# A change to a kernel

A Trainium2 kernel in raw Bass. Each change is traced through the code before it is run; then its result is given, and at the end why.

## The inputs

The reference program's inputs, by name, type and shape:

~~~text
x: float32 [3125, 256]
src: int32 [53125]
dst: int32 [53125]
edge_weight: float32 [53125]
L1_gnn_W_heads: float32 [8, 64, 256]
L1_gnn_b_heads: float32 [8, 64]
L1_gnn_a_heads: float32 [8, 128]
L1_gnn_g_heads: float32 [8, 64]
L1_gnn_beta_heads: float32 [8, 64]
L1_gnn_W_out: float32 [256, 512]
L1_gnn_b_out: float32 [256]
L1_gnn_a_out: float32 [512]
L1_gnn_g_out: float32 [256]
L1_gnn_beta_out: float32 [256]
~~~

## The kernel

This version passes the check below. Parts that the changes do not touch are left out, as marked.

~~~python
import concourse.bass as bass
from concourse import mybir
from contextlib import ExitStack
F32 = mybir.dt.float32
I32 = mybir.dt.int32
BF16 = mybir.dt.bfloat16
FP16 = mybir.dt.float16
U16 = mybir.dt.uint16
ALU = mybir.AluOpType
ACT = mybir.ActivationFunctionType
AX = mybir.AxisListType
P = 128
N = 3125
C = 256
HALF = C // 2
E = 53125
HEADS, D = 8, 64
HD = HEADS * D
T = -(-N // P)
LAST = N - (T - 1) * P
COLS = 420
# ... lines 22 to 25 left out
CHUNKS = GROUPS * GP
QUAD = 4
QUADS = CHUNKS // QUAD
# ... lines 29 to 32 left out
W1 = HD + HEADS
W2 = C + 1
BATCH = 10
BATCHES = COLS // BATCH
ACT_COLS = 4
CUT = (0, 14 * SLOTS, CHUNKS)
WIDEST = max(CUT[1], CHUNKS - CUT[1])
SPREAD = 52
RING = 2
# ... lines 42 to 50 left out
FIRST = next(q for q in range(QUADS) if tiles_done(2 * q + 2))
BLOCKS = [range(tiles_done(2 * q), tiles_done(2 * q + 2)) for q in range(FIRST, QUADS)]
# ... lines 53 to 56 left out
def build(nc, x, src, dst, edge_weight, W_heads, b_heads, a_heads, g_heads, beta_heads,
          W_out, b_out, a_out, g_out, beta_out, out):
    ctx = ExitStack()
    with ctx:
        def sb(name, shape, dt=F32):
            return ctx.enter_context(nc.sbuf_tensor(name, shape, dt))
        def sem(name):
            return ctx.enter_context(nc.semaphore(name))
        ctx.enter_context(nc.allow_non_contiguous_dma(reason="small weight vectors"))
        bank = [ctx.enter_context(nc.psum_tensor(f"bank{i}", [P, 512], F32)) for i in range(8)]
# ... lines 67 to 77 left out
        ident = sb("ident", [P, P])
        ident_bf = sb("ident_bf", [P, P], BF16)
        before = sb("before", [P, P])
        ones = sb("ones", [P, COLS])
# ... lines 82 to 92 left out
        featT = carve(10 * HD, 2, HD)
        off_by = carve(10 * HD, 2 * QUAD, P)
        scratch2 = sb("scratch2", [P, 7 * COLS])
        def row_of(n, width=COLS):
            return scratch2[:, n * COLS:n * COLS + width]
        lo_i, tile_f, pos, pos_i = row_of(0).bitcast(I32), row_of(1), row_of(2), row_of(3).bitcast(I32)
        rank = row_of(4, 2 * COLS).rearrange("p (a c) -> p a c", a=2)
        mask_now = row_of(6).bitcast(BF16).rearrange("p (a c) -> p a c", a=2)
        s_odd, s_node = row_of(4, WIDEST), row_of(5, WIDEST)
        iota_i = row_of(2, 512).bitcast(I32)
        stage = row_of(0, 2 * W1).rearrange("p (a c) -> p a c", a=2)
        at = 2 * W1
        head_mean = scratch2[:, at:at + T * HEADS].rearrange("p (t h) -> p t h", h=HEADS)
        head_var = scratch2[:, at + T * HEADS:at + 2 * T * HEADS].rearrange("p (t h) -> p t h", h=HEADS)
        xs = sb("xs", [P, T, C])
        work = sb("work", [P, T, HD])
# ... lines 109 to 112 left out
        norm = work[:, :, 0:C]
        acc = {"S": work[:, :, C:C + HALF + 1], "D": work[:, :, 0:HALF + 1]}
        s_src1 = sb("s_src1", [P, T, HEADS])
        s_src2 = sb("s_src2", [P, T, 1])
        s_rest = [scratch[:, 9 * HD + i * T * HEADS:9 * HD + (i + 1) * T * HEADS].rearrange("p (t h) -> p t h", h=HEADS) for i in range(2)]
# ... lines 118 to 120 left out
        half_f = {"S": given[:, 2, :], "D": given[:, 1, :]}
# ... lines 122 to 125 left out
        lane = {"S": pairs(6, BF16), "D": pairs(10, BF16)}
        chunk = {"S": pairs(7, FP16), "D": pairs(11, FP16)}
        half_index = {"S": pairs(8, FP16), "D": pairs(12, FP16)}
        odd_and_lo = {"S": given[:, 9, :], "D": given[:, 13, :]}
# ... lines 130 to 141 left out
            return a.bitcast(dt).rearrange("p (j c) -> p j c", c=P)
        oh_lane = [ring_field(r, 0) for r in range(RING)]
        oh_w = [[ring_field(r, 1 + f) for f in range(3)] for r in range(RING)]
        oh_i2 = [ring_field(r, 4) for r in range(RING)]
        oh_i1 = [ring_field(r, 5, FP16) for r in range(RING)]
        s_lo = {o: sb(f"s_lo_{o}", [P, CHUNKS]) for o in "SD"}
# ... lines 148 to 153 stand in the diff
        chunk_rows = rows_near[:, :, :].rearrange("p a c -> p (a c)")[:, SLOTS * (HALF + 1):SLOTS * (HALF + 1) + BATCH * WIDEST // 2]
        oh_chunk = [a.bitcast(BF16).rearrange("p (j c) -> p j c", c=WIDEST) for a in (scratch[:, BATCH * FIELDS // 2:SLOT_W], chunk_rows)]
        def sum0(g):
            return bank[4 + g // 2 % 3][:, g % 2 * (HALF + 1):(g % 2 + 1) * (HALF + 1)]
        def scores1(t):
            return bank[7 if t % 2 else 1][:, 0:2 * HEADS]
# ... lines 160 to 163 left out
        wh = oh_flat[:, 0:4 * C].rearrange("p (k c) -> p k c", c=C)
        wo = oh_flat[:, 4 * C:4 * C + 2 * HD].rearrange("p (k c) -> p k c", c=HD)
        z_rings = [rows_near[:, :, :].rearrange("p a c -> p (a c)")[:, 0:4 * HD], rows_near[:, :, :].rearrange("p a c -> p (a c)")[:, 4 * HD:8 * HD],
                   oh_flat[:, 0:4 * HD]]
        def z_block(n, k):
            return z_rings[n % 3][:, k * HD:(k + 1) * HD]
        def exp_block(n, k):
            at = (n % 2 * 4 + k) * HD
            return given[:, :, :].rearrange("p a c -> p (a c)")[:, at:at + HD]
        score = sb("score", [P, 2, QUAD * HEADS])
        lrelu = sb("lrelu", [P, 2, QUAD * HEADS])
        e_att = sb("e_att", [P, 2, QUAD * HEADS])
        gains = sort_ring[:, 0:3 * (HD + C)]
        s_parts = sort_ring[:, 3 * (HD + C):3 * (HD + C) + 3 * T * HEADS // 2].bitcast(BF16).rearrange("p (f t h) -> p f t h", f=3, h=HEADS)
        cols, cols_neg = gains[:, 0:8], gains[:, 8:16]
        go, betao = gains[:, 2 * HD:2 * HD + C], gains[:, 2 * HD + C:2 * (HD + C)]
        bias = {"1": gains[:, 2 * (HD + C):2 * (HD + C) + HD], "2": gains[:, 2 * (HD + C) + HD:3 * (HD + C)]}
        whT = sb("whT", [P, 2, HD])
        ah = sb("ah", [P, 4 * 2 * HEADS])
        ahT = sb("ahT", [P, 2, 2 * HEADS])
        bh_col = sb("bh_col", [P, 4])
        bah = sb("bah", [P, 2 * HEADS])
        woT = sb("woT", [P, 4, C + 2])
        ao = sb("ao", [P, 4])
        bo_col = sb("bo_col", [P, 2])
        bao = sb("bao", [P, 2])
# ... lines 190 to 223 left out
        tab_1 = [sem(f"tab_1{i}") for i in range(2)]
        tab_2 = [sem(f"tab_2{i}") for i in range(2)]
# ... lines 226 to 235 left out
        lrelu_ready = {o: sem(f"lrelu_ready_{o}") for o in "12"}
        e_ready = {o: sem(f"e_ready_{o}") for o in "12"}
        msg_ready = {o: sem(f"msg_ready_{o}") for o in "12"}
        featT_psum = {o: sem(f"featT_psum_{o}") for o in "12"}
        featT_ready = {o: sem(f"featT_ready_{o}") for o in "12"}
# ... lines 241 to 246 stand in the diff
        head_vars = sem("head_vars")
        head_std = sem("head_std")
        head_scales = sem("head_scales")
        head_normed = sem("head_normed")
        relu_made = sem("relu_made")
# ... lines 252 to 265 left out
        def part_beside(phase, step):
            if phase == 0 and step >= CUT[1] // QUAD:
                return 2, "D", 0, batch_after(step - CUT[1] // QUAD)
            return (1, "S", 1, batch_after(step)) if phase == 0 else (3, "D", 1, batch_after(step))
        def tile_numbers(engine, o, at, n):
            return nc.values_load_multi_w_load_instructions(
                group_tile[o][0:1, bass.ds(at, n)], engines=[engine], min_val=0, max_val=T - 1,
                skip_runtime_bounds_check_because="clamped to T - 1 when made")[1]
        block = ctx.enter_context(nc.Block())
        @block.sync
        def _(sp):
            sp.wait_ge(q_pad, 3)
            for k, d, a in (("src", src, nat["src"]), ("dst", dst, nat["dst"]), ("w", edge_weight, nat_w)):
                sp.dma_start(a[0:FULL, :], d[0:FULL * COLS].rearrange("(p c) -> p c", c=COLS)).then_inc(q_edges[k], 16)
                sp.dma_start(a[FULL:FULL + 1, 0:TAIL], d[FULL * COLS:E][None, :]).then_inc(q_edges[k], 16)
            sp.wait_ge(pad_row, 1)
            sp.dma_start(xs[:, 0:T - 1, :], x[0:(T - 1) * P, :].rearrange("(t p) c -> p t c", p=P)).then_inc(q_x, 16)
            sp.dma_start(xs[0:LAST, T - 1, :], x[(T - 1) * P:N, :]).then_inc(q_x, 16)
            sp.dma_start(wh[:, :, :], W_heads.rearrange("(k q) d f -> (q d) k f", q=2)).then_inc(q_weights, 16)
            sp.wait_ge(q_pad, 4)
            for q in range(2):
                for s in range(2):
                    sp.dma_start(ah[D * q:D * q + D, q + HEADS * s:q + HEADS * s + 18 * 3 + 1:18],
                                 a_heads.rearrange("(k q) (s d) -> q s d k", q=2, s=2)[q, s]).then_inc(q_weights, 16)
            sp.dma_start(bh_col[:, :], b_heads.rearrange("(k q) d -> (q d) k", q=2)).then_inc(q_weights, 16)
            sp.dma_start(wo[:, :, :], W_out.rearrange("(k p) f -> p k f", p=P)).then_inc(q_weights, 16)
            sp.dma_start(ao[:, :], a_out.rearrange("(a p) -> p a", p=P)).then_inc(q_weights, 16)
            sp.dma_start(bo_col[:, :], b_out.rearrange("(k p) -> p k", p=P)).then_inc(q_weights, 16)
            sp.wait_ge(normed, T)
            for table, half in ((table_a, 0), (table_b, 1)):
                sp.dma_start(table.rearrange("(t p) c -> p t c", p=P),
                             work[:, :, half * HALF:(half + 1) * HALF]).then_inc(tab_ab, 16)
            sp.wait_ge(edges_sorted, 4)
            sp.dma_start(bias["1"], b_heads.rearrange("h d -> (h d)").partition_broadcast(P)).then_inc(q_gains, 16)
            sp.dma_start(bias["2"], b_out.partition_broadcast(P)).then_inc(q_gains, 16)
            sp.dma_start(cols[:, 0:4], g_heads.rearrange("(k q) d -> (q d) k", q=2)).then_inc(q_gains, 16)
            sp.dma_start(cols[:, 4:8], beta_heads.rearrange("(k q) d -> (q d) k", q=2)).then_inc(q_gains, 16)
            sp.dma_start(go[:, :], g_out.partition_broadcast(P)).then_inc(q_gains, 16)
            sp.dma_start(betao[:, :], beta_out.partition_broadcast(P)).then_inc(q_gains, 16)
# ... lines 305 to 310 stand in the diff
                sp.wait_ge(final_ready, t + 1)
                sp.dma_start(out[t * P:t * P + n, :], final[0:n, t % 4, :]).then_inc(q_out[t % 4], 16)
            for k in range(4):
                sp.wait_ge(q_out[k], 16 * ((T + 3 - k) // 4))
        @block.gpsimd
        def _(pool):
            nc.gpsimd.iota(iota_i[:, :], pattern=[[1, 512]], base=0, channel_multiplier=0).then_inc(iota_made, 1)
            nc.gpsimd.iota(row_i[:, :], pattern=[[0, 1]], base=0, channel_multiplier=1).then_inc(iota_made, 1)
            nc.gpsimd.memset(xs[:, T - 1, :], 0.0).then_inc(pad_row, 1)
            nc.gpsimd.memset(work[:, :, C:HD], 0.0).then_inc(acc_zeroed, 1)
            def gather(table, to, order, c):
                nc.gpsimd.indirect_dma_start(
                    out=to, out_offset=None, in_=table[:, :],
                    in_offset=bass.IndirectOffsetOnAxis(ap=s_idx[order][:, c:c + 1], axis=0),
                ).then_inc(gathered[c % SLOTS], 16)
            def gather_layer0(phase, order, table):
                for c in range(CHUNKS):
# ... lines 328 to 330 left out
                    gather(table, rows0[:, c % SLOTS, 0:HALF], order, c)
            def gather_layer1(o, table, width):
                for c in range(CHUNKS):
# ... lines 334 to 337 left out
                    gather(table, row_slots(c % SLOTS, 1)[:, 0, 0:width], "S", c)
            linked = [0]
            def link(ins):
                linked[0] += 1
                ins.then_inc(pool_chain, 1)
                pool.wait_ge(pool_chain, linked[0])
            g = nc.gpsimd
            def both(a):
                return a.unsqueeze(2).to_broadcast([P, COLS, 2])
            def weight_parts():
# ... lines 348 to 350 left out
                link(g.tensor_tensor(a, nat_w[:, :], a, ALU.subtract))
                link(g.tensor_copy(w_part[1], both(a)))
                link(g.tensor_copy(b, w_part[1][:, :, 0]))
                link(g.tensor_tensor(b, a, b, ALU.subtract))
                link(g.tensor_copy(w_part[2], both(b)))
            def index_fields(o, n):
# ... lines 357 to 359 left out
                link(g.tensor_tensor(bits[1], bits[1], bits[2], ALU.add))
                g.tensor_scalar(odd_and_lo[o], bits[1], 1.0, None, ALU.add).then_inc(fields_made, 1)
# ... lines 362 to 366 left out
            nc.gpsimd.memset(acc["D"], 0.0).then_inc(acc_zeroed, 1)
            gather_layer0(0, "S", table_a)
            gather_layer0(1, "D", table_b)
            def clear(o, t, width):
                n = next(n for n, b in enumerate(BLOCKS if o == "1" else HEAD_BLOCKS) if t in b)
                pool.wait_ge(featT_psum[o], n + 1 if o == "1" else 4 * (n + 1))
                nc.gpsimd.memset(work[:, t, 0:width], 0.0).then_inc(acc_cleared, 1)
            for t in range(T):
                clear("1", t, HD)
            pool.wait_ge(tab_1[0], 16 * ((T + 1) // 2))
            pool.wait_ge(tab_1[1], 16 * (T // 2))
            gather_layer1("1", table_1, W1)
            for n in range(len(HEAD_BLOCKS) + 3):
                if 2 <= n < len(HEAD_BLOCKS) + 2:
                    pool.wait_ge(head_scales, n - 1)
                    for t in HEAD_BLOCKS[n - 2]:
                        y = work[:, t, :].rearrange("p (h d) -> p h d", h=HEADS)
                        nc.gpsimd.tensor_tensor(y, y, head_var[:, t, :].unsqueeze(2).to_broadcast([P, HEADS, D]), ALU.mult).then_inc(head_normed, 1)
                if n < len(HEAD_BLOCKS):
                    pool.wait_ge(head_sum, n + 1)
                    for t in HEAD_BLOCKS[n]:
                        y = work[:, t, :].rearrange("p (h d) -> p h d", h=HEADS)
                        nc.gpsimd.tensor_tensor(y, y, head_mean[:, t, :].unsqueeze(2).to_broadcast([P, HEADS, D]), ALU.subtract).then_inc(centred, 1)
                if n >= 3:
                    for t in HEAD_BLOCKS[n - 3]:
                        clear("2", t, C)
            pool.wait_ge(tab_2[0], 16 * ((T + 1) // 2))
            pool.wait_ge(tab_2[1], 16 * (T // 2))
            gather_layer1("2", table_2, W2)
            for t in range(T):
                pool.wait_ge(scaled, t + 1)
                nc.gpsimd.tensor_tensor(work[:, t, 0:C], work[:, t, 0:C], betao[:, :], ALU.add).then_inc(offset_added, 1)
        @block.scalar
        def _(act):
            def place_fields(part, o, b):
                n = part * BATCHES + b
                act.wait_ge(lane_ready, n + 1)
                for j in range(BATCH):
                    c = b * BATCH + j
                    last = nc.scalar.activation(oh_i2[n % RING][:, j, :], oh_lane[n % RING][:, j, :], ACT.Copy,
                                                scale=odd_and_lo[o][:, c:c + 1])
                    if j < ACT_COLS:
                        last = nc.scalar.activation(oh_i1[n % RING][:, j, :], oh_lane[n % RING][:, j, :], ACT.Copy,
                                                    scale=half_f[o][:, c:c + 1])
                last.then_inc(fields_ready, 1)
            def scale_rows(o, phase, q):
                for k in range(QUAD):
                    c, slot = q * QUAD + k, (q * QUAD + k) % SLOTS
                    act.wait_ge(gathered[slot], 16 * (phase * ROUNDS + c // SLOTS + 1))
                    nc.scalar.activation(rows0[:, slot, 0:HALF], rows0[:, slot, 0:HALF], ACT.Copy,
                                         scale=s_w[o][:, c:c + 1]).then_inc(rows_scaled, 1)
            def normalise(t):
                nc.scalar.activation(norm[:, bass.ds(t, 1), :].rearrange("p t c -> p (t c)"), xs[:, bass.ds(t, 1), :].rearrange("p t c -> p (t c)"),
                                     ACT.Relu, bias=nbias[:, bass.ds(t, 1)], scale=rstd[:, bass.ds(t, 1)]).then_inc(normed, 1)
            act.wait_ge(pe_chain, 1)
            for m in range(2):
                nc.scalar.copy(whT[:, m, :], bank[m][:, :])
                nc.scalar.copy(woT[:, 2 * m:2 * m + 2, 0:C], bank[2 + m][:, :].rearrange("p (k c) -> p k c", k=2))
            nc.scalar.copy(ahT[:, :, :].rearrange("p k c -> p (k c)"), bank[4][:, 0:32])
            nc.scalar.copy(woT[:, :, C:C + 2], bank[4][:, 32:40].rearrange("p (k c) -> p k c", c=2))
            nc.scalar.copy(bah[:, :], bank[5][:, 0:16])
            nc.scalar.copy(bao[:, :], bank[5][:, 16:18]).then_inc(w_evac, 1)
            act.wait_ge(fields_made, 1)
            for b in range(BATCHES):
                if b == 15:
                    act.wait_ge(moments_ready, T)
                    nc.scalar.activation(rstd[:, :], mv[:, :, 1], ACT.Sqrt, bias=eps[:, :]).then_inc(std_ready, 1)
                    act.wait_ge(nb_ready, 1)
                for t in range(2 * (b - 16), min(T, 2 * (b - 15))) if b >= 16 else ():
                    normalise(t)
                place_fields(0, "S", b)
            def block_features(n):
                act.wait_ge(featT_psum["1"], n + 1)
                if n >= 2:
# ... lines 441 to 448 stand in the diff
                    act.wait_ge(nb_ready, 1 + n)
                    for t in BLOCKS[n - 1]:
                        normalise(t)
                if 0 <= n < len(BLOCKS):
                    a, b = BLOCKS[n].start, BLOCKS[n].stop
                    act.wait_ge(moments_ready, T + b)
                    nc.scalar.activation(rstd[:, a:b], mv[:, a:b, 1], ACT.Sqrt, bias=eps[:, :]).then_inc(std_ready, 1)
            act.wait_ge(fields_made, 2)
            for o, phase in (("S", 0), ("D", 1)):
                for q in range(QUADS):
                    scale_rows(o, phase, q)
                    part, po, h, b = part_beside(phase, q)
                    if b is not None:
# ... lines 462 to 468 stand in the diff
                def one_hots(q, u):
                    side = u % 2 * QUAD
                    if not isinstance(q, int) or q >= 2:
                        act.wait_ge(oh_ready[o], q - 1)
                    for k in range(QUAD):
                        last = nc.scalar.activation(off_by[:, side + k, :], iota_f[:, 0:P], ACT.Abs, scale=-1.0,
                                                    bias=s_lo["S"][:, bass.ds(q * QUAD + k, 1)])
                    last.then_inc(off_made[o], 1)
                    act.wait_ge(off_made[o], q + 1)
                    nc.scalar.activation(oh[:, u % UNROLL * QUAD:(u % UNROLL + 1) * QUAD, :], off_by[:, side:side + QUAD, :], ACT.Relu,
                                         scale=-1.0, bias=ones[:, 0:1]).then_inc(oh_ready[o], 1)
# ... lines 480 to 486 left out
                def turn(i):
                    for u in range(UNROLL):
                        q = i * UNROLL + u
                        if not isinstance(i, int) or q + 1 < QUADS:
                            weights(i * UNROLL + (u + 1), u + 1)
                        if not isinstance(i, int) or q + 2 < QUADS:
                            transposed(i * UNROLL + (u + 2), u)
                        if not isinstance(i, int) or q + 3 < QUADS:
# ... lines 495 to 497 left out
                act.wait_ge(dense_psum[o], T)
# ... lines 499 to 516 left out
            def head_features(n):
                w = P * len(HEAD_BLOCKS[n])
                for k in range(4):
                    at = 4 * n + k
                    act.wait_ge(featT_psum["2"], at + 1)
                    if n >= 3:
                        act.wait_ge(dense_psum["2"], HEAD_BLOCKS[n - 3].stop)
                    if n >= 2:
                        act.wait_ge(z_made, at - 7)
                    e = exp_block(n, k)[:, 0:w]
                    nc.scalar.activation(e, bank[k][:, 0:w], ACT.Relu, scale=cols_neg[:, k:k + 1], bias=cols_neg[:, 4 + k:5 + k]).then_inc(relu_made, 1)
                    nc.scalar.activation(z_block(n, k)[:, 0:w], bank[k][:, 0:w], ACT.Identity, scale=cols[:, k:k + 1],
                                         bias=cols[:, 4 + k:5 + k]).then_inc(featT_ready["2"], 1)
                    act.wait_ge(relu_made, at + 1)
                    nc.scalar.activation(e, e, ACT.Exp, scale=-1.0).then_inc(exp_made, 1)
            act.wait_ge(cols_made, 1)
            for n in range(len(HEAD_BLOCKS) + 2):
# ... lines 534 to 539 left out
                if 1 <= n <= len(HEAD_BLOCKS):
                    a, b = HEAD_BLOCKS[n - 1].start, HEAD_BLOCKS[n - 1].stop
                    act.wait_ge(head_vars, n)
                    nc.scalar.activation(head_var[:, a:b, :], head_var[:, a:b, :], ACT.Sqrt, bias=eps[:, :], scale=1.0 / D).then_inc(head_std, 1)
# ... lines 544 to 547 left out
            nc.scalar.activation(rstd[:, :], mv[:, :, 1], ACT.Sqrt, bias=eps[:, :]).then_inc(std_ready, 1)
            act.wait_ge(nb_ready, 2 + len(BLOCKS))
            for t in range(T + 2):
                if t < T:
                    act.wait_ge(gained, t + 1)
                    nc.scalar.activation(work[:, t, 0:C], work[:, t, 0:C], ACT.Copy, scale=rstd[:, t:t + 1]).then_inc(scaled, 1)
# ... lines 554 to 556 left out
        def _(pe):
            def prefix(n):
                pe.wait_ge(counted, T * (n + 1))
                nc.tensor.matmul(bank[6][:, 0:T], before[:, :], count[:, :], start=True, stop=True)
                nc.tensor.matmul(bank[7][:, 0:T], ones[:, 0:P], count[:, :], start=True, stop=True).then_inc(offsets, 1)
                pe.wait_ge(tiles_found, n + 1)
                for j in range(2):
                    last = nc.tensor.matmul(bank[7][0:1, (2 + j) * P:(3 + j) * P], tile_of[:, j:j + 1], ident[:, :],
                                            start=True, stop=True)
                last.then_inc(tiles_in_row, 1)
# ... lines 567 to 569 left out
            for k in range(4):
                for m in range(2):
                    nc.tensor.transpose(bank[m][:, k * P:(k + 1) * P], wh[:, k, m * P:(m + 1) * P], ident[:, :])
            for k in range(2):
                for m in range(4):
                    b = bank[2 + m // 2][:, (m % 2) * C + k * P:(m % 2) * C + (k + 1) * P]
                    nc.tensor.transpose(b, wo[:, k, m * P:(m + 1) * P], ident[:, :])
# ... lines 577 to 587 left out
            for k in range(2):
                last = nc.tensor.matmul(bank[5][:, 16:18], bo_col[:, k:k + 1].to_broadcast([P, P]), ao[:, k:k + 3:2],
                                        start=(k == 0), stop=(k == 1))
            last.then_inc(pe_chain, 1)
            def place(part, h, b):
                n, at, to = part * BATCHES + b, CUT[h], CUT[h + 1]
                if b == 0 and part >= 2:
                    pe.wait_ge(edges_sorted, part - 1)
                pe.wait_ge(col_ready, n + 1)
                pe.wait_ge(fields_ready, n + 1)
                for j in range(BATCH):
                    start, stop = b == 0 and j == 0, b == BATCHES - 1 and j == BATCH - 1
                    chunks = oh_chunk[n % RING][:, j, 0:to - at]
                    for f in range(3):
                        nc.tensor.matmul(bank[0][:, at:to], oh_w[n % RING][f][:, j, :], chunks, start=start and f == 0, stop=stop and f == 2)
                    nc.tensor.matmul(bank[1][:, at:to], oh_i1[n % RING][:, j, :], chunks, start=start, stop=stop)
                    last = nc.tensor.matmul(bank[2][:, at:to], oh_i2[n % RING][:, j, :], chunks, start=start, stop=stop)
                last.then_inc(col_free, 1)
# ... lines 606 to 615 left out
            pe.wait_ge(w_evac, 1)
            for b in range(BATCHES):
                place(0, 0, b)
                if b == 14:
                    prefix(1)
            def block_dense(n):
# ... lines 622 to 635 stand in the diff
                if n >= 1:
                    pe.wait_ge(featT_ready["1"], n)
                for t in BLOCKS[n]:
                    at = (t - BLOCKS[n].start) * C
                    for k in range(2):
                        last = nc.tensor.transpose(bank[0][:, at + k * P:at + (k + 1) * P], norm[:, t, k * P:(k + 1) * P], ident[:, :])
                last.then_inc(featT_psum["1"], 1)
            def beside_rows(q):
                n = q - FIRST - 4
                if 0 <= n - 1 < len(BLOCKS):
                    block_dense(n - 1)
                if 0 <= n < len(BLOCKS):
                    block_transposes(n)
            for o, phase in (("S", 0), ("D", 1)):
                for q in range(QUADS):
                    sum_rows(o, phase, q)
                    part, po, h, b = part_beside(phase, q)
                    if b is not None:
                        place(part, h, b)
                    if phase:
                        beside_rows(q)
            for q in range(QUADS, QUADS + 5):
                beside_rows(q)
            def head_transposes(n):
                pe.wait_ge(head_normed, HEAD_BLOCKS[n].stop)
                for k in range(4):
                    if n >= 1:
                        pe.wait_ge(featT_ready["2"], 4 * (n - 1) + k + 1)
                    for t in HEAD_BLOCKS[n]:
                        j = t - HEAD_BLOCKS[n].start
                        last = nc.tensor.transpose(bank[k][:, j * P:(j + 1) * P], work[:, t, k * P:(k + 1) * P], ident[:, :])
                    last.then_inc(featT_psum["2"], 1)
            def head_dense(n):
                pe.wait_ge(z_made, 4 * n + 4)
                for t in HEAD_BLOCKS[n]:
                    j = t - HEAD_BLOCKS[n].start
                    if t >= 4:
                        pe.wait_ge(dense_dve["2"], t - 3)
                    for k in range(4):
                        last = nc.tensor.matmul(bank[4 + t % 4][:, 0:C + 2], z_block(n, k)[:, j * P:(j + 1) * P], woT[:, k, :],
                                                start=(k == 0), stop=(k == 3))
                    last.then_inc(dense_psum["2"], 1)
# ... lines 678 to 683 left out
            def attend(o):
                heads, width = (HEADS, HD) if o == "1" else (1, C)
                def transposed(q, u):
                    pe.wait_ge(oh_ready[o], q + 1)
                    for k in range(QUAD):
                        upper = oh[:, u % UNROLL * QUAD + k, :].bitcast(BF16)[:, 1:2 * P:2]
                        last = nc.tensor.transpose(turned[u % 2][:, k * P:(k + 1) * P], upper, ident_bf[:, :])
                    last.then_inc(ohT_psum[o], 1)
                def source_scores(q, u, tiles):
# ... lines 693 to 695 left out
                    for k in range(QUAD):
                        for f in range(3):
                            last = nc.tensor.matmul(bank[2 + u % 2][:, k * heads:(k + 1) * heads], ohT[:, u % 2, k * P:(k + 1) * P],
                                                    s_parts[:, f, bass.ds(tiles[k // 2], 1), 0:heads].rearrange("p t h -> p (t h)"),
                                                    start=(f == 0), stop=(f == 2))
                    last.then_inc(ssrc_ready[o], 1)
                def sums(q, u):
                    for k in range(QUAD):
# ... lines 704 to 706 left out
                        m = msg[:, u % 2 * QUAD + k, 0:width]
                        if o == "1":
                            lanes, rows = oh[:, u * QUAD + k, :], m
                        else:
                            lanes, rows = m[:, 0:P], row_slots(u * QUAD + k, 1)[:, 0, 0:width]
                        mm = nc.tensor.matmul(bank[4 + u % 2 * 2 + k // GP][:, 0:width], lanes, rows,
# ... lines 713 to 715 left out
                def turn(i):
                    n = 2 * UNROLL if not isinstance(i, int) or i < ROUNDS - 1 else 2 * UNROLL - 2
                    tiles = tile_numbers(mybir.EngineType.PE, "S", i * (2 * UNROLL) + (TILE_AT + 2), n)
                    for u in range(UNROLL):
                        q = i * UNROLL + u
                        if not isinstance(i, int) or q + 1 < QUADS:
                            source_scores(i * UNROLL + (u + 1), u + 1, tiles[2 * u:2 * u + 2])
                        if not isinstance(i, int) or q + 2 < QUADS:
                            transposed(i * UNROLL + (u + 2), u + 2)
                        sums(q, u)
                transposed(0, 0)
                transposed(1, 1)
                source_scores(0, 0, tile_numbers(mybir.EngineType.PE, "S", TILE_AT, 2))
                turn(0)
                for i in range(1, ROUNDS - 1):
# ... lines 731 to 736 stand in the diff
            attend("2")
        @block.vector
        def _(dve):
            v = nc.vector
            linked = [0]
            def link(ins):
                linked[0] += 1
                ins.then_inc(dve_chain, 1)
                dve.wait_ge(dve_chain, linked[0])
            v.memset(nat["src"][:, :], T * P).then_inc(q_pad, 1)
            v.memset(nat["dst"][:, :], T * P).then_inc(q_pad, 1)
            v.memset(nat_w[:, :], 0.0).then_inc(q_pad, 1)
# ... lines 749 to 754 stand in the diff
            dve.wait_ge(iota_made, 2)
            link(v.tensor_copy(iota_f[:, :], iota_i[:, :]))
            link(v.tensor_copy(row_f[:, :], row_i[:, :]))
            link(v.tensor_scalar(pad_at[:, :], row_f[:, :], float(-FULL), 0.0, ALU.add, ALU.max))
            link(v.tensor_scalar(pad_at[:, :], pad_at[:, :], float(COLS), float(P * CHUNKS + 1), ALU.mult, ALU.add))
            v.tensor_copy(group_no[:, 0:1], row_f[:, :])
            v.tensor_scalar(group_no[:, 1:2], row_f[:, :], float(P), None, ALU.add)
            v.tensor_copy(pairs_made[:, 0:P // 2].bitcast(BF16), iota_i[:, 0:P])
            v.tensor_copy(pairs_made[:, P // 2:].bitcast(FP16), iota_i[:, 0:CHUNKS])
            v.tensor_scalar(ident[:, :], iota_f[:, 0:P], row_f[:, :], None, ALU.is_equal)
# ... lines 765 to 771 left out
            def tile_statistics(t):
                v.bn_stats(stats[:, bass.ds(t, 1), :].rearrange("p t c -> p (t c)"),
                           xs[:, bass.ds(t, 1), :].rearrange("p t c -> p (t c)")).then_inc(stats_ready, 1)
# ... lines 775 to 777 left out
            def scales(n, a, b):
                dve.wait_ge(std_ready, n + 1)
                link(v.reciprocal(rstd[:, a:b], rstd[:, a:b]))
                v.scalar_tensor_tensor(out=nbias[:, a:b], in0=mv[:, a:b, 0], scalar=-1.0, in1=rstd[:, a:b],
                                       op0=ALU.mult, op1=ALU.mult).then_inc(nb_ready, 1)
# ... lines 783 to 791 left out
            def count_tile(t, mask):
                v.tensor_scalar(mask, tile_f[:, :], float(t), 0.0, ALU.is_equal, ALU.add,
                                accum_out=count[:, t:t + 1]).then_inc(counted, 1)
            def rank_tile(t, mask, before, between=None):
                side = t % 2
                v.tensor_tensor_scan(rank[:, side, :], ones[:, :], mask, first[:, t:t + 1], ALU.mult, ALU.add).then_inc(ranked, 1)
# ... lines 798 to 806 left out
            def first_positions(n):
# ... lines 808 to 816 left out
                for j in range(2):
                    last = v.tensor_scalar(pos[:, 0:T], cap_sum[:, :], group_no[:, j:j + 1], 0.0, ALU.is_le, ALU.add,
# ... lines 819 to 833 left out
            def place_batch(part, o, h, b):
                n, width = part * BATCHES + b, CUT[h + 1] - CUT[h]
# ... lines 836 to 840 left out
                def across(a, w):
                    return a.rearrange("p (c two) -> p c two", two=2).unsqueeze(1).to_broadcast([P, BATCH, w // 2, 2])
                dve.wait_ge(col_free, n + 1)
                v.tensor_tensor(two(oh_lane[slot]), across(iota_lane[:, :], P), along(lane[o], P), ALU.is_equal).then_inc(lane_ready, 1)
                v.tensor_tensor(two(oh_chunk[slot][:, :, 0:width]), across(iota_chunk[:, CUT[h]:CUT[h + 1]], width),
                                along(chunk[o], width), ALU.is_equal)
                dve.wait_ge(lane_ready, n + 1)
                for f in range(3):
                    v.tensor_tensor(two(oh_w[slot][f]), two(oh_lane[slot]), along(w_part[f], P), ALU.mult)
                skip = ACT_COLS
                v.tensor_tensor(two(oh_i1[slot][:, skip:, :]), two(oh_lane[slot][:, skip:, :]), along(half_index[o], P, skip),
                                ALU.mult).then_inc(col_ready, 1)
            def merge(part, o, h):
                at, to = CUT[h], CUT[h + 1]
                odd, node = s_odd[:, 0:to - at], s_node[:, 0:to - at]
                dve.wait_ge(col_free, RING + (part + 1) * BATCHES)
                link(v.tensor_scalar(node, bank[2][:, at:to], -1.0, None, ALU.add))
                link(v.tensor_scalar(odd, node, float(P), None, ALU.is_ge))
                v.scalar_tensor_tensor(out=s_idx[o][:, at:to], in0=bank[1][:, at:to], scalar=2.0, in1=odd, op0=ALU.mult, op1=ALU.add)
                v.tensor_copy(s_w[o][:, at:to], bank[0][:, at:to])
                link(v.scalar_tensor_tensor(out=s_lo[o][:, at:to], in0=odd, scalar=-float(P), in1=node, op0=ALU.mult, op1=ALU.add))
                dve.sem_inc(edges_sorted, 1)
            def one_hots(o, phase, q):
                dve.wait_ge(chunks_summed, phase * CHUNKS + q * QUAD + QUAD)
                v.tensor_tensor(oh[:, q * QUAD % SLOTS:q * QUAD % SLOTS + QUAD, :],
                                (iota_f[:, 0:P] if phase and q >= FIRST else iota_sum).unsqueeze(1).to_broadcast([P, QUAD, P]),
                                s_lo[o][:, q * QUAD:(q + 1) * QUAD].unsqueeze(2).to_broadcast([P, QUAD, P]),
                                ALU.is_equal).then_inc(oh_ready[o], 1)
            def add_group(o, acc, tile, g, psum, banks):
                dve.wait_ge(sum_free[o], g + banks)
                a = acc[:, bass.ds(tile, 1), :].rearrange("p t c -> p (t c)")
                v.tensor_add(a, a, psum).then_inc(sum_free[o], 1)
            def add_sums(o, phase, q, tiles):
                dve.wait_ge(chunks_summed, SLOTS + phase * CHUNKS + QUAD * (q + 1))
                for j in range(2):
                    g = q * 2 + j
                    add_group(o, acc[o], tiles[j], g, sum0(g), SUMS0)
            def layer0(o, phase, between):
                one_hots(o, phase, 0)
                for q in range(QUADS + 2):
                    if q % 4 == 0:
                        tiles = tile_numbers(mybir.EngineType.DVE, o, TILE_AT + 2 * q - 4, min(8, GROUPS + 4 - 2 * q))
                    if q + 1 < QUADS:
                        one_hots(o, phase, q + 1)
                    if q >= 2:
                        add_sums(o, phase, q - 2, tiles[q % 4 * 2:q % 4 * 2 + 2])
                    part, po, h, b = part_beside(phase, q)
                    if b is not None:
                        place_batch(part, po, h, b)
                        if b == BATCHES - 1:
# ... lines 891 to 897 stand in the diff
                link(v.tensor_tensor(mean, mean, rdeg[:, a:b, :].to_broadcast([P, b - a, HALF]), ALU.mult))
                link(v.tensor_tensor(half[:, a:b, :], half[:, a:b, :], mean, ALU.add))
            dve.wait_ge(q_edges["src"], 32)
            split_key(nat["src"])
            for t in range(T):
                count_tile(t, in_tile[:, t, :])
# ... lines 904 to 906 left out
            for t in range(T):
                last = rank_tile(t, in_tile[:, t, :], 0)
            chunks_and_lanes("S", 0, last)
# ... lines 910 to 915 left out
            for b in range(BATCHES):
# ... lines 917 to 928 left out
                if 17 <= b < 17 + T:
                    last = rank_tile_again(b - 17, T)
                if b == 16 + T:
                    link(last)
                place_batch(0, "S", 0, b)
            merge(0, "S", 0)
            chunks_and_lanes("D", 1, None)
            dve.wait_ge(acc_zeroed, 1)
            dve.wait_ge(pe_chain, 1)
# ... lines 938 to 958 stand in the diff
                    tile_moments(t, T)
            def beside_rows(q):
                if q == 56:
                    dve.wait_ge(sum_free["S"], GROUPS + SUMS0)
                    degrees("S", 0, T)
                if q >= 60 and q % 4 == 0 and (q - 60) // 4 < T // BLOCK:
# ... lines 965 to 975 stand in the diff
                    block_rows(n)
            layer0("D", 1, beside_rows)
            for n in range(4):
                beside_rows(QUADS + 2 + n)
            def attend(o):
                heads, width = (HEADS, HD) if o == "1" else (1, C)
                acc = work[:, :, 0:width]
                dve.sem_inc(sum_free[o], 4)
                part, rest = [s_parts[:, f, :, 0:heads] for f in range(3)], [r[:, :, 0:heads] for r in s_rest]
                s_src = s_src1 if o == "1" else s_src2
                link(v.tensor_copy(part[0], s_src[:, :, :]))
                link(v.tensor_tensor(rest[0], s_src[:, :, :], part[0], ALU.subtract))
                link(v.tensor_copy(part[1], rest[0]))
                link(v.tensor_tensor(rest[1], rest[0], part[1], ALU.subtract))
                v.tensor_copy(part[2], rest[1]).then_inc(s_split, 1)
                def scores(i, q, u):
# ... lines 992 to 996 left out
                    v.tensor_tensor(score[:, u % 2, 0:n].rearrange("p (k h) -> p k h", h=heads),
                                    bank[2 + u % 2][:, 0:n].rearrange("p (k h) -> p k h", h=heads),
                                    row_slots(u % UNROLL * QUAD, QUAD)[:, :, width:width + heads], ALU.add).then_inc(z_ready[o], 1)
                    dve.wait_ge(z_ready[o], q + 1)
                    v.scalar_tensor_tensor(out=lrelu[:, u % 2, 0:n], in0=score[:, u % 2, 0:n], scalar=ALPHA,
                                           in1=score[:, u % 2, 0:n], op0=ALU.mult, op1=ALU.max).then_inc(lrelu_ready[o], 1)
                def messages(q, u):
                    dve.wait_ge(e_ready[o], q + 1)
                    for k in range(QUAD):
                        row = row_slots(u * QUAD + k, 1)[:, 0, 0:width]
                        e, m = e_att[:, u % 2, k * heads:(k + 1) * heads], msg[:, u % 2 * QUAD + k, 0:width]
                        if heads == 1:
                            ins = v.tensor_scalar(m[:, 0:P], oh[:, u * QUAD + k, :], e, None, ALU.mult)
                        else:
                            ins = v.tensor_tensor(m.rearrange("p (h d) -> p h d", h=heads),
                                                  row.rearrange("p (h d) -> p h d", h=heads),
                                                  e.unsqueeze(2).to_broadcast([P, heads, D]), ALU.mult)
                        ins.then_inc(msg_ready[o], 1)
                def add_groups(q, u, tiles):
                    for j in range(2):
                        dve.wait_ge(sum_ready[o], q * 2 + (j + 1))
                        add_group(o, acc, tiles[j], q * 2 + j, bank[4 + u % 2 * 2 + j][:, 0:width], 4)
                def turn(i):
                    tiles = tile_numbers(mybir.EngineType.DVE, "S", i * (2 * UNROLL) + (TILE_AT - 2), 2 * UNROLL)
                    for u in range(UNROLL):
                        q, static = i * UNROLL + u, isinstance(i, int)
                        messages(q, u)
                        if not static or q + 1 < QUADS:
# ... lines 1025 to 1032 left out
                add_groups(QUADS - 1, UNROLL - 1, tile_numbers(mybir.EngineType.DVE, "S", TILE_AT + GROUPS - 2, 2))
            v.tensor_scalar(cols_neg, cols, -1.0, None, ALU.mult).then_inc(cols_made, 1)
            dve.wait_ge(acc_cleared, T)
            dve.wait_ge(dense_dve["1"], T)
            attend("1")
            dve.wait_ge(sum_free["1"], GROUPS + 4)
            def per_head(a):
                return a.rearrange("p (h d) -> p h d", h=HEADS)
            def elu(n, slot, y):
                dve.wait_ge(exp_ready, n + 1)
                return v.scalar_tensor_tensor(out=y, in0=neg_exp[:, slot, 0:y.shape[-1]], scalar=-1.0, in1=y, op0=ALU.add, op1=ALU.max)
            def head_means(n):
                a, b = HEAD_BLOCKS[n].start, HEAD_BLOCKS[n].stop
                for t in HEAD_BLOCKS[n]:
                    last = v.tensor_reduce(head_mean[:, t, :], per_head(work[:, t, :]), AX.X, ALU.add)
                link(last)
                v.tensor_scalar(head_mean[:, a:b, :], head_mean[:, a:b, :], 1.0 / D, None, ALU.mult).then_inc(head_sum, 1)
            def head_variances(n):
                for t in HEAD_BLOCKS[n]:
                    dve.wait_ge(squared, t + 1)
                    last = v.tensor_reduce(head_var[:, t, :], per_head(square[:, t % 8, :]), AX.X, ALU.add).then_inc(square_used, 1)
# ... lines 1054 to 1059 left out
            def head_elu(n):
                w = P * len(HEAD_BLOCKS[n])
                for k in range(4):
                    dve.wait_ge(exp_made, 4 * n + k + 1)
                    z = z_block(n, k)[:, 0:w]
                    v.scalar_tensor_tensor(out=z, in0=exp_block(n, k)[:, 0:w], scalar=-1.0, in1=z, op0=ALU.add, op1=ALU.max).then_inc(z_made, 1)
            for n in range(len(HEAD_BLOCKS) + 5):
                if 2 <= n < len(HEAD_BLOCKS) + 2:
                    head_scale(n - 2)
                if n < len(HEAD_BLOCKS):
                    head_means(n)
                if 1 <= n <= len(HEAD_BLOCKS):
                    head_variances(n - 1)
                if 3 <= n < len(HEAD_BLOCKS) + 3:
# ... lines 1074 to 1080 stand in the diff
            dve.wait_ge(sum_free["2"], GROUPS + 4)
            def finish(t):
                y = work[:, t, 0:C]
                elu(t, t % 2, y).then_inc(z_done, 1)
                dve.wait_ge(z_done, t + 1)
                if t >= 4:
                    dve.wait_ge(q_out[t % 4], 16 * (t // 4))
                v.tensor_tensor(final[:, t % 4, :], y, xs[:, t, :], ALU.add).then_inc(final_ready, 1)
            for t in range(T):
                v.bn_stats(stats[:, t, :], work[:, t, 0:C]).then_inc(stats_ready, 1)
# ... lines 1091 to 1093 left out
            for t in range(T):
                v.scalar_tensor_tensor(out=work[:, t, 0:C], in0=work[:, t, 0:C], scalar=mv[:, t, 0:1], in1=go[:, :],
                                       op0=ALU.subtract, op1=ALU.mult).then_inc(gained, 1)
                if t == 0:
                    dve.wait_ge(std_ready, 2 + len(BLOCKS))
# ... lines 1099 to 1105 left out
def kernel(**inputs):
# ... lines 1107 to 1116 left out
    args.append(nc.dram_tensor("out_x", (N, C), _mybir.dt.float32, kind="ExternalOutput").ap())
    build(nc, *args)
    return _run(nc, [arrays], core_ids=[0]).results[0]["out_x"]
~~~

## The check

Each version is built for the chip and then run in the instruction-level simulator with its race detector on. The run must end, and the outputs must be finite and agree with the reference within bounds. A version can fail by a data race, a semaphore race, a deadlock, NaN or inf, wrong values, a read of memory that it has not written, or a refusal by the build. The simulator fills memory that was never written with NaN and refuses most reads of bytes that still belong to an earlier tile.

## Change 1, to the kernel above

~~~diff
--- before.py
+++ after.py
@@ -148,6 +148,8 @@
         s_idx = {o: sb(f"s_idx_{o}", [P, CHUNKS], I32) for o in "SD"}
         s_w = {o: sb(f"s_w_{o}", [P, CHUNKS]) for o in "SD"}
         rdeg = sb("rdeg", [P, T, 1])
+        bias_rows = sb("bias_rows", [3, HD + 2 * HEADS], BF16)
+        ones_bf = sb("ones_bf", [3, P], BF16)
         rows_near = sb("rows_near", [P, SLOTS // 2, W1])
         rows_far = given[:, :, :].rearrange("p a c -> p (a c)")[:, 0:SLOTS // 2 * W1].rearrange("p (a c) -> p a c", c=W1)
         rows0 = rows_near[:, :, :].rearrange("p a c -> p (a c)")[:, 0:SLOTS * (HALF + 1)].rearrange("p (a c) -> p a c", c=HALF + 1)
@@ -241,6 +243,8 @@
         dense_psum = {o: sem(f"dense_psum_{o}") for o in "12"}
         dense_dve = {o: sem(f"dense_dve_{o}") for o in "12"}
         acc_cleared = sem("acc_cleared")
+        bias_split = sem("bias_split")
+        dense_copied = sem("dense_copied")
         s_split = sem("s_split")
         cols_made = sem("cols_made")
         head_sum = sem("head_sum")
@@ -305,6 +309,8 @@
             for o, table, width, landed in (("1", table_1, W1, tab_1), ("2", table_2, W2, tab_2)):
                 for t in range(T):
                     sp.wait_ge(dense_dve[o], t + 1)
+                    if o == "1":
+                        sp.wait_ge(dense_copied, t + 1)
                     sp.dma_start(table[t * P:(t + 1) * P, :], stage[:, t % 2, 0:width]).then_inc(landed[t % 2], 16)
             for t in range(T):
                 n = P if t < T - 1 else LAST
@@ -441,8 +447,16 @@
                     act.wait_ge(dense_psum["1"], BLOCKS[n - 2].stop)
                 w = C * len(BLOCKS[n])
                 nc.scalar.copy(featT[:, n % 2, 0:w], bank[0][:, 0:w]).then_inc(featT_ready["1"], 1)
+            def dense_rows(n):
+                for t in BLOCKS[n]:
+                    act.wait_ge(dense_psum["1"], t + 1)
+                    if t >= 2:
+                        act.wait_ge(tab_1[t % 2], 16 * (t // 2))
+                    nc.scalar.copy(stage[:, t % 2, 0:HD], bank[2 + t % 2][:, 0:HD]).then_inc(dense_copied, 1)
             def beside_rows(q):
                 n = q - FIRST - 3
+                if 0 <= n - 3 < len(BLOCKS):
+                    dense_rows(n - 3)
                 if 0 <= n - 2 < len(BLOCKS):
                     block_features(n - 2)
                 if 0 <= n - 1 < len(BLOCKS):
@@ -462,7 +476,7 @@
                         place_fields(part, po, b)
                     if phase:
                         beside_rows(q)
-            for q in range(QUADS, QUADS + 5):
+            for q in range(QUADS, QUADS + 6):
                 beside_rows(q)
             def attend(o):
                 heads = HEADS if o == "1" else 1
@@ -622,14 +636,19 @@
                 pe.wait_ge(featT_ready["1"], n + 1)
                 for t in BLOCKS[n]:
                     at = (t - BLOCKS[n].start) * C
+                    if t == 0:
+                        pe.wait_ge(bias_split, 1)
                     if t >= 2:
                         pe.wait_ge(dense_dve["1"], t - 1)
+                        pe.wait_ge(dense_copied, t - 1)
                     for k in range(2):
                         nc.tensor.matmul(bank[2 + t % 2][:, 0:HD], featT[:, n % 2, at + k * P:at + (k + 1) * P], whT[:, k, :],
-                                         start=(k == 0), stop=(k == 1))
+                                         start=(k == 0), stop=False)
+                    nc.tensor.matmul(bank[2 + t % 2][:, 0:HD], ones_bf[:, :], bias_rows[:, 0:HD], start=False, stop=True)
                     for k in range(2):
-                        last = nc.tensor.matmul(scores1(t), featT[:, n % 2, at + k * P:at + (k + 1) * P], ahT[:, k, :],
-                                                start=(k == 0), stop=(k == 1))
+                        nc.tensor.matmul(scores1(t), featT[:, n % 2, at + k * P:at + (k + 1) * P], ahT[:, k, :],
+                                         start=(k == 0), stop=False)
+                    last = nc.tensor.matmul(scores1(t), ones_bf[:, :], bias_rows[:, HD:HD + 2 * HEADS], start=False, stop=True)
                     last.then_inc(dense_psum["1"], 1)
             def block_transposes(n):
                 pe.wait_ge(normed, T + BLOCKS[n].stop)
@@ -731,6 +750,7 @@
                     turn(i)
                 turn(ROUNDS - 1)
             pe.wait_ge(dense_dve["1"], T)
+            pe.wait_ge(dense_copied, T)
             attend("1")
             dense_2()
             pe.wait_ge(dense_dve["2"], T)
@@ -749,6 +769,7 @@
             v.memset(ah[:, :], 0.0).then_inc(q_pad, 1)
             v.memset(ones[:, :], 1.0)
             v.memset(eps[:, :], EPS)
+            v.memset(ones_bf[:, :], 1.0)
             v.memset(rows0[:, :, HALF:HALF + 1], 1.0)
             for o in "SD":
                 v.memset(group_tile[o][0:1, 0:TILE_AT], 0)
@@ -891,7 +912,7 @@
                             merge(part, po, h)
                     between(q)
             def degrees(o, a, b):
-                link(v.tensor_scalar(rdeg[:, a:b, :], acc[o][:, a:b, HALF:HALF + 1], 1.0, None, ALU.max))
+                link(v.tensor_tensor(rdeg[:, a:b, :], acc[o][:, a:b, HALF:HALF + 1], ones[:, a:b].unsqueeze(2), ALU.max))
                 link(v.reciprocal(rdeg[:, a:b, :], rdeg[:, a:b, :]))
             def add_means(o, half, a, b):
                 mean = acc[o][:, a:b, 0:HALF]
@@ -938,21 +959,46 @@
             dve.wait_ge(fields_made, 2)
             layer0("S", 0, lambda q: None)
             dve.wait_ge(acc_zeroed, 2)
-            def dense(o, width, ns, s_src, landed, t):
-                dve.wait_ge(dense_psum[o], t + 1)
+            def split_bias():
+                full, rest = row_of(0, HD + 2 * HEADS)[0:3, :], row_of(2, HD + 2 * HEADS)[0:3, :]
+                part = row_of(4, HD + 2 * HEADS).bitcast(BF16)[0:3, 0:HD + 2 * HEADS]
+                whole = row_of(5, HD + 2 * HEADS)[0:3, :]
+                v.tensor_copy(full[:, 0:HD], bias["1"][0:3, :])
+                link(v.tensor_copy(full[:, HD:], bah[0:3, :]))
+                link(v.tensor_copy(part, full))
+                link(v.tensor_scalar(whole, part, ident[0:3, 0:1], None, ALU.mult))
+                for f in range(1, 3):
+                    link(v.tensor_tensor(rest, full, part, ALU.subtract))
+                    link(v.tensor_copy(full, rest))
+                    link(v.tensor_copy(part, full))
+                    link(v.scalar_tensor_tensor(out=whole, in0=part, scalar=ident[0:3, f:f + 1], in1=whole, op0=ALU.mult, op1=ALU.add))
+                v.tensor_copy(bias_rows[:, :], whole).then_inc(bias_split, 1)
+            def block_scores(n):
+                for t in BLOCKS[n]:
+                    dve.wait_ge(dense_psum["1"], t + 1)
+                    if t >= 2:
+                        dve.wait_ge(tab_1[t % 2], 16 * (t // 2))
+                    s = scores1(t)
+                    v.tensor_copy(s_src1[:, t, :], s[:, 0:HEADS])
+                    v.tensor_copy(stage[:, t % 2, HD:W1], s[:, HEADS:2 * HEADS]).then_inc(dense_dve["1"], 1)
+            def dense(t):
+                dve.wait_ge(dense_psum["2"], t + 1)
                 if t >= 2:
-                    dve.wait_ge(landed[t % 2], 16 * (t // 2))
-                psum = bank[2 + t % 2] if o == "1" else bank[4 + t % 4]
-                v.tensor_tensor(stage[:, t % 2, 0:width], psum[:, 0:width], bias[o], ALU.add)
-                s = scores1(t) if o == "1" else psum[:, width:width + 2]
-                b_s = bah if o == "1" else bao
-                v.tensor_tensor(s_src[:, t, :], s[:, 0:ns], b_s[:, 0:ns], ALU.add)
-                v.tensor_tensor(stage[:, t % 2, width:width + ns], s[:, ns:2 * ns], b_s[:, ns:2 * ns], ALU.add).then_inc(dense_dve[o], 1)
+                    dve.wait_ge(tab_2[t % 2], 16 * (t // 2))
+                to, psum = stage[:, t % 2, :], bank[4 + t % 4]
+                v.tensor_tensor(to[:, 0:C], psum[:, 0:C], bias["2"], ALU.add)
+                v.tensor_tensor(s_src2[:, t, :], psum[:, C:C + 1], bao[:, 0:1], ALU.add)
+                v.tensor_tensor(to[:, C:C + 1], psum[:, C + 1:C + 2], bao[:, 1:2], ALU.add).then_inc(dense_dve["2"], 1)
+            def block_means(n):
+                for t in BLOCKS[n]:
+                    last = v.scalar_tensor_tensor(out=xs[:, t, HALF:C], in0=acc["D"][:, t, 0:HALF], scalar=rdeg[:, t, :],
+                                                  in1=xs[:, t, HALF:C], op0=ALU.mult, op1=ALU.add)
+                link(last)
             def block_rows(n):
                 a, b = BLOCKS[n].start, BLOCKS[n].stop
                 dve.wait_ge(sum_free["D"], SUMS0 + 2 * (FIRST + n + 1))
                 degrees("D", a, b)
-                add_means("D", xs[:, :, HALF:C], a, b)
+                block_means(n)
                 for t in BLOCKS[n]:
                     tile_statistics(t)
                 for t in BLOCKS[n]:
@@ -965,11 +1011,11 @@
                     t = (q - 60) // 4 * BLOCK
                     add_means("S", xs[:, :, 0:HALF], t, t + BLOCK)
                 n = q - FIRST - 2
-                if n == 0:
+                if n == -3:
                     dve.wait_ge(q_gains, 16 * 6)
+                    split_bias()
                 if 0 <= n - 4 < len(BLOCKS):
-                    for t in BLOCKS[n - 4]:
-                        dense("1", HD, HEADS, s_src1, tab_1, t)
+                    block_scores(n - 4)
                 if 0 <= n - 1 < len(BLOCKS):
                     scales(n, BLOCKS[n - 1].start, BLOCKS[n - 1].stop)
                 if 0 <= n < len(BLOCKS):
@@ -1074,7 +1120,7 @@
                     head_elu(n - 3)
                 if n >= 5:
                     for t in HEAD_BLOCKS[n - 5]:
-                        dense("2", C, 1, s_src2, tab_2, t)
+                        dense(t)
             dve.wait_ge(acc_cleared, 2 * T)
             dve.wait_ge(dense_dve["2"], T)
             attend("2")
~~~

### Trace

1. The hunks in order.
   - New SBUF: `bias_rows` [3, 528] BF16 (HD + 2·HEADS = 512 + 16) and `ones_bf` [3, 128] BF16.
   - New semaphores: `bias_split` and `dense_copied`.
   - SP waits for `dense_copied` as well as `dense_dve["1"]` before each table_1 store from `stage`.
   - ACT gains `dense_rows`, which copies bank 2/3 to `stage[.., 0:HD]`; its tail loop goes one trip further.
   - PE adds a K=3 BF16 matmul to each of the two groups of a tile, and waits for `bias_split` and `dense_copied`. It also waits for `dense_copied` T before `attend("1")`.
   - DVE gains the `ones_bf` memset, and `degrees` takes a tensor max with `ones`.
   - DVE gains `split_bias`, `block_scores`, a layer-2-only `dense(t)` and `block_means`. The q_gains wait moves from n == 0 to n == -3.

2. Space. The two tensors add 1056 + 256 bytes per partition. Several shapes (`given`, `scratch`, the sort ring) stand in omitted lines, so the total cannot be formed; the growth is small.

3. Does `split_bias` form the bias? Trip 0: full = b, part = bf16(b), whole = part·ident[:, 0], so only row 0 is nonzero. Trip f=1: rest = full − part, full = rest, part = bf16(full), and row 1 receives it. Trip f=2 does the same for row 2. Each op that is read next is inside `link`. The first copy is unlinked, but the second is linked and the VectorE queue is strict FIFO. `whole` already holds BF16 values, so the last cast is exact. Three ones times three rows give b to about 24 bits.

4. Do its temporaries overlap? In fp32 columns of `scratch2` (2940 wide): full 0–528, rest 840–1368, part 1680–1944 (528 BF16), whole 2100–2628. They are disjoint and inside.
   Earlier owners are `lo_i`, `tile_f`, `pos`, `pos_i`, `rank`, `mask_now`, `s_odd` and `s_node`, all sorting data, and `iota_i`. The last reader shown is `merge`, whose last op is linked. The pool's field work is closed by `dve.wait_ge(fields_made, 2)`.
   A later owner is `stage`, 0–1040. ACT writes it only after `dense_psum["1"]`, and PE reaches that after `bias_split`, incremented after every temporary's use.

5. Is the earlier wait a deadlock? n == -3 is q = FIRST − 1. `q_gains` 96 needs SP past `edges_sorted` 4, which is DVE's own merge of part 3, beside phase 1. `batch_after` and `tiles_done` are omitted. SPREAD = 52 and the S degrees at q == 56 suggest that sorting ends near step 52. FIRST can be estimated: 53125/256 is about 208 groups before 25 tiles' padding, so a guaranteed finished tile comes near q = 103, with two tiles a quad after it. Moreover, block features go into `bank[0]`, which `place` holds until sorting ends. The wait appears to follow the merge by a wide margin, although the deciding formulas are not shown.

6. Who orders the read of `bah`? ACT writes it before `w_evac`. The printed lines show no direct wait of DVE on w_evac. PE does `pe.wait_ge(w_evac, 1)` before its first `place`, and DVE waits for `col_free` from these placements. The chain reaches DVE before phase 1. The bias row is ordered by the wait for 96 = 6·16, all six DMAs.

7. The PE operands. lhsT `ones_bf` [3, 128] and rhs [3, 512] or [3, 16] give [128, 512] and [128, 16], all from partition 0. The wide output is exactly one 2 KiB bank. The bank 2/3 group and the bank 1/7 group are separate banks, so one `start` does not clear the other's written-bits. Only k == 0 has start, and the new matmul has start=False, stop=True; it adds. Each instruction has matching operand dtypes and PSUM stays FP32. `ones_bf` is set early on DVE, before the `bias_split` increment on that FIFO engine.

8. PSUM reuse. Tile 0 uses banks 2 and 1, tile 1 banks 3 and 7, tile 2 banks 2 and 1 again. At t=2 PE waits `dense_dve` 1 and `dense_copied` 1, which covers both readers of tile 0. At t=24 it waits 23 and 23, that is, tile 22. ACT reads banks 2/3 and DVE reads 1/7, so the two readers do not meet in a bank. `attend` reuses banks 2 and 3; `pe.wait_ge(dense_copied, T)` closes ACT's last read.

9. `stage` reuse. Slot t % 2 is written by ACT in 0:512 and by DVE in 512:520, which are disjoint. Both wait `tab_1[t % 2]` ≥ 16·(t//2): t=2 needs 16, t=24 needs 192 on tab_1[0]. SP's store of tile t waits t + 1 on both counters. At most one store per semaphore is in flight, since tile t+2 needs writes that waited for tile t's. The full count means landed data, as the Trainium skill's DMA page says of the 16 increments.

10. Last trips. With B = QUADS − FIRST blocks, ACT's block m is at q = FIRST + 6 + m, the last at QUADS + 5, inside `range(QUADS, QUADS + 6)`. DVE's block m is at the same q; its extra four calls end at QUADS + 5. PE's block m is at FIRST + 5 + m, the last at QUADS + 4, inside its +5 range. All T tiles are counted, so SP and PE receive T.

11. Can the three engines form a cycle? Take step s.
    - PE's block s−F−5 needs featT of that block (ACT step s) and copies and scores of block s−F−6 (ACT and DVE step s).
    - ACT at step s first runs `dense_rows(s−F−6)`. This needs PE's step s−1, plus stores of tiles two back, scored by DVE in step s−1.
    - DVE at step s needs PE's step s−1 for scores, then `std_ready` for block s−F−3 from ACT step s.
    - ACT's normalise needs `nb_ready` from DVE step s−1.
    - DVE's next one-hots and group adds need row sums about two quads back, before PE's dense of s.
    A block is at most two tiles (C·len ≤ 512 in bank 0), so t−2 never lies in the same block. No arc returns to the same or a later point.

12. `featT` reuse waits for `dense_psum["1"]`, now attached to the last bias matmul, after both reads. `s_src1` is copied before the incremented op, and DVE waits `dense_dve["1"]` T before `attend`.

13. `degrees` and `block_means`. `ones[:, a:b].unsqueeze(2)` is [P, b−a, 1], matching both operands, and max with 1.0 is unchanged. `block_means` computes acc·rdeg + xs per tile, with a [P, 1] FP32 scalar from a linked reciprocal. It no longer writes acc, and `link(last)` precedes statistics. `norm` overlaps acc["D"] but is written by ACT only after `nb_ready`. The xs columns HALF:C match the old call.

14. Layer 2. `dense(t)` keeps `dense_psum["2"]`, `tab_2`, bias["2"], bao[:, 0:1] and bao[:, 1:2], and one increment per tile. It is the old arithmetic with ns = 1. SP requires the new counter only for o == "1".

15. Weighing. No fault followed from a printed line. The open points are the position of FIRST against the last merge, and SBUF room, both behind omitted lines with small apparent risk. The riskiest new access is ACT's read of banks 2/3 beside PE's rewrite, closed by `pe.wait_ge(dense_copied, t - 1)`; the shared stage slot is closed by SP's double wait. The forecast is a pass.

Verdict before the run: it passes the check (chance of passing: 84 in 100).

### Result

The version passed the check.

## Why change 1 passed

A near version failed with a data race:

~~~text
PsumBankConflict: PSUM bank conflict (core 0): PE WRITE(bank1) and the earlier DVE READ(bank1) both use PSUM bank 1, partitions 0-31, and nothing orders them: the earlier instruction is DVE instruction #2061 and engine PE is only synchronized with DVE instructions through #2046.
Prior Instruction I-51779 : DVE TensorCopy out=[dt.float32@scratch2_set+512:[[2940, 128], [1, 8]]] in=[dt.float32@bank1_set+8:[[512, 128], [1, 8]]]  update:S[dense_dve_1]++1
[cut]
~~~

From that version to this one:

~~~diff
--- before.py
+++ after.py
@@ -640,4 +640,5 @@
                         pe.wait_ge(bias_split, 1)
                     if t >= 2:
+                        pe.wait_ge(dense_dve["1"], t - 1)
                         pe.wait_ge(dense_copied, t - 1)
                     for k in range(2):
@@ -974,6 +975,6 @@
                 v.tensor_copy(bias_rows[:, :], whole).then_inc(bias_split, 1)
             def block_scores(n):
-                dve.wait_ge(dense_psum["1"], BLOCKS[n].stop)
                 for t in BLOCKS[n]:
+                    dve.wait_ge(dense_psum["1"], t + 1)
                     if t >= 2:
                         dve.wait_ge(tab_1[t % 2], 16 * (t // 2))
~~~

Bank 1 is reused every second tile, and each tile now has two readers. ACT copies the features from bank 2 or 3, and DVE copies the scores from `bank[7 if t % 2 else 1]`. A new PE write at tile t therefore needs both readers of tile t - 2. The lines `pe.wait_ge(dense_dve["1"], t - 1)` and `pe.wait_ge(dense_copied, t - 1)` supply one each.

The near version had only the second. From t = 4 on, the indirect path was too old: ACT's copy of tile t - 2 waits on `tab_1`, whose store waited on `dense_dve["1"]`, but for tile t - 4; at t = 2, ACT's copy of tile 0 does not wait on `tab_1` at all. Nothing covered DVE's score read of tile t - 2. The message names that pair: a PE write of bank 1 against DVE #2061, which writes `scratch2_set+512` from `bank1_set+8` and increments `dense_dve_1`. That is `stage[:, t % 2, HD:W1]` with slot 0, an even tile, while PE was synchronized only through #2046.

The added wait closes it. The DVE wait per tile instead of per block likely plays no part in the race (not run separately). The rule that two engines' accesses to one bank and quadrant must be ordered is in the message and on the PSUM page, where an unordered overlap is a hardware error.

The trace in hindsight. The forecast was right. Step 8 decided it: at t=2 both waits ask for 1, at t=24 both ask for 23, which is tile 22 finished by both readers. Step 15 named the `dense_copied` wait as the line for the riskiest access; the near run shows that its neighbour for `dense_dve["1"]` guards the other bank pair, as step 8 already held. Step 5 rested on left-out formulas and an estimate of FIRST, and step 2 could not form the space total; the pass settles both for the build and the simulator. Step 6 also leaned on `col_free` increments partly behind omitted lines.

To carry over. When a change splits one PSUM evacuation between two engines, list the readers of each bank and check that the next PE write waits for each of them at the reuse distance. A wait on one reader may imply the other only for an older tile.
